# A change to a kernel

A Trainium2 kernel in Tile for eight cores. Each change is traced through the code before it is run; then its result is given, and at the end why.

## The inputs

From the reference program:

~~~python
kernel_name = 'mk_prb_d1_jaxref_r4_d96c4e'
~~~

The reference program's inputs, by name, type and shape, before any split over the cores:

~~~text
L0_attn_x: bfloat16 [8, 512, 256]
L0_attn_Wg: bfloat16 [256, 256]
L0_attn_bg: bfloat16 [256]
L0_attn_Wv: bfloat16 [256, 256]
L0_attn_bv: bfloat16 [256]
L0_attn_Wd: bfloat16 [256, 256]
L0_attn_bd: bfloat16 [256]
L0_ffn_Wg: bfloat16 [8, 256]
L0_ffn_bg: bfloat16 [8]
L0_ffn_bias: bfloat16 [8]
L0_ffn_W1: bfloat16 [8, 1024, 256]
L0_ffn_b1: bfloat16 [8, 1024]
L0_ffn_W2: bfloat16 [8, 256, 1024]
L0_ffn_b2: bfloat16 [8, 256]
L0_ffn_Ws1: bfloat16 [1024, 256]
L0_ffn_bs1: bfloat16 [1024]
L0_ffn_Ws2: bfloat16 [256, 1024]
L0_ffn_bs2: bfloat16 [256]
~~~

## The kernel

This version passes the check below.

~~~python
from contextlib import ExitStack
import concourse.bass as bass
from concourse import mybir
from concourse.kernels.custom_comms.mesh import tile_mesh_allgather_device
F32 = mybir.dt.float32
BF = mybir.dt.bfloat16
F16 = mybir.dt.float16
I32 = mybir.dt.int32
U32 = mybir.dt.uint32
U16 = mybir.dt.uint16
ACT = mybir.ActivationFunctionType
ALU = mybir.AluOpType
AX = mybir.AxisListType
T, D, H, E = 512, 256, 1024, 8
NT = T // 128
KD = D // 128
HB = H // 128
NOV = 7
NTILE = E + NOV
NSLOT = NTILE * 128
def input_shard_spec():
    return {"L0_attn_x": (("core_a", "core_b", "hbm"), None, None)}
def kernel(tc, ins, outs):
    nc = tc.nc
    ins = {k: v[tuple(slice(None) for _ in v.shape)] for k, v in ins.items()}
    out = outs[0][:, :, :]
    x = ins["L0_attn_x"]
    with (
        ExitStack() as ctx,
        tc.sbuf_pool(name="wts", bufs=1) as wts,
        tc.sbuf_pool(name="const", bufs=1) as cp,
        tc.sbuf_pool(name="work", bufs=1) as wp,
        tc.sbuf_pool(name="stg", bufs=2) as stp,
        tc.sbuf_pool(name="hid", bufs=4) as hid,
        tc.psum_pool(name="pacc", bufs=1) as pacc,
        tc.psum_pool(name="ps", bufs=4) as ps,
        tc.psum_pool(name="psy", bufs=2) as psy,
    ):
        wall = wts.tile([128, E, 4096], BF, name="wall")
        wsh = wts.tile([128, 4096], BF, name="wsh")
        xs = wp.tile([128, NT, D], BF, name="xs")
        xv = x.rearrange("b (t p) d -> p (b t) d", p=128)
        wgr = cp.tile([E, D], BF, name="wgr")
        brt = cp.tile([2, E], BF, name="brt")
        bas = cp.tile([6, 128], BF, name="bas")
        b1r = cp.tile([72, 128], BF, name="b1r")
        b2m = cp.tile([E + 1, D], BF, name="b2m")
        nc.sync.dma_start(out=xs[:, 0:2, :], in_=xv[:, 0:2, :])
        nc.scalar.dma_start(out=xs[:, 2:4, :], in_=xv[:, 2:4, :])
        nc.sync.dma_start(out=wgr[:], in_=ins["L0_ffn_Wg"])
        nc.scalar.preload_act_table(ACT.Sqrt)
        wa = {}
        for n in ("Wg", "Wv", "Wd"):
            w = cp.tile([128, KD, D], BF, name=f"wa_{n}")
            nc.scalar.dma_start(out=w[:], in_=ins[f"L0_attn_{n}"].rearrange("(k p) e -> p k e", p=128))
            wa[n] = w
        def w1v(a):
            return a[:, 0:2048].rearrange("p (k h) -> p k h", k=KD)
        def w2v(a):
            return a[:, 2048:4096].rearrange("p (h d) -> p h d", h=HB)
        nc.sync.dma_start_transpose(out=w1v(wsh), in_=ins["L0_ffn_Ws1"])
        nc.sync.dma_start_transpose(out=w2v(wsh), in_=ins["L0_ffn_Ws2"])
        for e in range(E):
            nc.sync.dma_start_transpose(out=w1v(wall[:, e, :]), in_=ins["L0_ffn_W1"][e])
            nc.sync.dma_start_transpose(out=w2v(wall[:, e, :]), in_=ins["L0_ffn_W2"][e])
        ctx.enter_context(tc.manual_schedule(engines={mybir.EngineType.PE, mybir.EngineType.Activation, mybir.EngineType.DVE, mybir.EngineType.Pool}))
        iot = dict(allow_small_or_imprecise_dtypes=True)
        ones = cp.tile([128, 128], BF, name="ones")
        nc.vector.memset(ones[:], 1.0)
        epst = cp.tile([128, 1], F32, name="epst")
        nc.vector.memset(epst[:], 1e-5)
        mask = wp.tile([128, NT + 1, E], BF, name="mask")
        nc.vector.memset(mask[:], 0.0)
        ext = wp.tile([128, E + 1], F32, name="ext")
        nc.vector.memset(ext[:], 896.0)
        one9 = cp.tile([128, E + 1], F32, name="one9")
        nc.vector.memset(one9[:], 1.0)
        wdb = wp.tile([128, NT, E + 1], BF, name="wdb")
        nc.vector.memset(wdb[:], 1.0)
        ident = cp.tile([128, 128], BF, name="ident")
        nc.gpsimd.memset(ident[:], 1.0)
        nc.gpsimd.affine_select(ident[:], ident[:], pattern=[[-1, 128]], compare_op=ALU.is_equal, fill=0.0, base=0, channel_multiplier=1)
        for j, n in enumerate(("bg", "bias")):
            nc.gpsimd.dma_start(out=brt[j:j + 1, :], in_=ins["L0_ffn_" + n].unsqueeze(0))
        for i, n in enumerate(("bg", "bv", "bd")):
            nc.gpsimd.dma_start(out=bas[2 * i:2 * i + 2, :], in_=ins[f"L0_attn_{n}"].rearrange("(k p) -> k p", p=128))
        io8 = cp.tile([128, 8], F32, name="io8")
        nc.gpsimd.iota(io8[:], pattern=[[1, 8]], base=0, channel_multiplier=0, **iot)
        tri = cp.tile([128, 128], BF, name="tri")
        nc.gpsimd.memset(tri[:], 1.0)
        nc.gpsimd.affine_select(tri[:], tri[:], pattern=[[1, 128]], compare_op=ALU.is_gt, fill=0.0, base=0, channel_multiplier=-1)
        io128 = cp.tile([128, 8], F32, name="io128")
        nc.gpsimd.iota(io128[:], pattern=[[128, 8]], base=0, channel_multiplier=0, **iot)
        nc.gpsimd.dma_start(out=b1r[64:72, :], in_=ins["L0_ffn_bs1"].rearrange("(k p) -> k p", p=128))
        nc.gpsimd.dma_start(out=b1r[0:64, :], in_=ins["L0_ffn_b1"].rearrange("e (k p) -> (e k) p", p=128))
        iolo = cp.tile([128, 8, 16], F16, name="iolo")
        nc.gpsimd.iota(iolo[:], pattern=[[0, 8], [1, 16]], base=0, channel_multiplier=0, **iot)
        iorow = cp.tile([128, T], F16, name="iorow")
        nc.gpsimd.iota(iorow[:], pattern=[[1, T]], base=0, channel_multiplier=0, **iot)
        io16 = cp.tile([128, NSLOT // 16], F16, name="io16")
        nc.gpsimd.iota(io16[:], pattern=[[16, NSLOT // 16]], base=0, channel_multiplier=0, **iot)
        tok2 = cp.tile([128, 2, NT], F32, name="tok2")
        nc.gpsimd.iota(tok2[:], pattern=[[0, 2], [256, NT]], base=0, channel_multiplier=2, **iot)
        tokid = cp.tile([128, 2, NT], F32, name="tokid")
        nc.gpsimd.iota(tokid[:], pattern=[[0, 2], [128, NT]], base=0, channel_multiplier=1, **iot)
        dum = ps.tile([128, T], F32, name="pA")
        for i in range(30):
            nc.tensor.matmul(dum[:, 0:128], ones[:], ones[:], start=True, stop=True)
        st = wp.tile([128, NT, 6], F32, name="st")
        mv = wp.tile([128, NT, 2], F32, name="mv")
        rstd = wp.tile([128, NT], F32, name="rstd")
        xn = wp.tile([128, NT, D], BF, name="xn")
        xT = wp.tile([128, KD, T], BF, name="xT")
        xTi = wp.tile([128, T, KD], BF, name="xTi")
        for hf in range(2):
            th = (2 * hf, 2 * hf + 1)
            for t in th:
                nc.vector.bn_stats(st[:, t, :], xs[:, t, :])
            for t in th:
                nc.vector.bn_aggr(mv[:, t, :], st[:, t, :])
            nc.scalar.activation(rstd[:, th[0]:th[1] + 1], mv[:, th[0]:th[1] + 1, 1], ACT.Sqrt, bias=epst[:])
        wgT = cp.tile([128, KD, E], BF, name="wgT")
        pt = ps.tile([128, KD, E], BF, name="pA")
        for k in range(KD):
            nc.tensor.transpose(pt[:, k, :], wgr[:, k * 128:(k + 1) * 128], ident[0:E, 0:E])
        nc.vector.tensor_copy(wgT[:], pt[:])
        nc.scalar.preload_act_table(ACT.Sigmoid)
        for hf in range(2):
            th = (2 * hf, 2 * hf + 1)
            nc.vector.reciprocal(rstd[:, th[0]:th[1] + 1], rstd[:, th[0]:th[1] + 1])
            for t in th:
                nc.vector.tensor_scalar(xn[:, t, :], xs[:, t, :], mv[:, t, 0:1], rstd[:, t:t + 1], ALU.subtract, ALU.mult)
                pt = ps.tile([128, KD, 128], BF, name="pA")
                for k in range(KD):
                    nc.tensor.transpose(pt[:, k, :], xn[:, t, k * 128:(k + 1) * 128], ident[:])
                nc.vector.tensor_copy(xT[:, :, t * 128:(t + 1) * 128], pt[:])
        nc.gpsimd.tensor_copy(xTi[:].rearrange("p t k -> p k t"), xT[:])
        nc.gpsimd.dma_start(out=b2m[0:E, :], in_=ins["L0_ffn_b2"])
        nc.gpsimd.dma_start(out=b2m[E:E + 1, :], in_=ins["L0_ffn_bs2"].unsqueeze(0))
        baT = cp.tile([128, 6], F32, name="baT")
        pt = ps.tile([128, 6], BF, name="pA")
        nc.tensor.transpose(pt[:], bas[:], ident[0:6, 0:6])
        nc.vector.tensor_copy(baT[:], pt[:])
        sc = wp.tile([128, NT, E], F32, name="sc")
        pr = ps.tile([128, NT, E], F32, name="pA")
        for t in range(NT):
            for kk in range(KD):
                nc.tensor.matmul(pr[:, t, :], xT[:, kk, t * 128:(t + 1) * 128], wgT[:, kk, :], start=kk == 0, stop=False)
            nc.tensor.matmul(pr[:, t, :], ones[0:2, :], brt[:], start=False, stop=True)
        nc.scalar.activation(sc[:], pr[:], ACT.Sigmoid)
        scT = wp.tile([128, KD, T], BF, name="scT")
        sbx = {}
        def proj(k):
            for i, (n, f) in enumerate((("Wg", ACT.Sigmoid), ("Wv", ACT.Tanh), ("Wd", ACT.Sigmoid))):
                pg = ps.tile([128, T], F32, name="pA")
                for kk in range(KD):
                    nc.tensor.matmul(pg[:], wa[n][:, kk, k * 128:(k + 1) * 128], xT[:, kk, :], start=kk == 0, stop=kk == KD - 1)
                s = wp.tile([128, T], F32, name=f"s_{n}{k}")
                nc.scalar.activation(s[:], pg[:], f, bias=baT[:, 2 * i + k:2 * i + k + 1])
                sbx[n, k] = s
            nc.gpsimd.tensor_mul(sbx["Wg", k][:], sbx["Wg", k][:], sbx["Wv", k][:])
        def scan(k):
            nc.vector.tensor_scalar(sbx["Wd", k][:], sbx["Wd", k][:], 0.998, 0.001, ALU.mult, ALU.add)
            nc.vector.tensor_tensor_scan(scT[:, k, :], sbx["Wd", k][:], sbx["Wg", k][:], 0.0, ALU.mult, ALU.add)
        mx = wp.tile([128, NT, 8], F32, name="mx")
        ix = wp.tile([128, NT, 8], U32, name="ix")
        for t in range(NT):
            nc.vector.max(mx[:, t, :], sc[:, t, :])
        for t in range(NT):
            nc.vector.max_index(ix[:, t, :], mx[:, t, :], sc[:, t, :])
        oh = wp.tile([128, 2, NT, E], BF, name="oh")
        nc.vector.tensor_tensor(
            oh[:].rearrange("p k t e -> p t k e"),
            io8[:].unsqueeze(1).unsqueeze(1).to_broadcast([128, NT, 2, E]),
            ix[:, :, 0:2].unsqueeze(3).to_broadcast([128, NT, 2, E]),
            ALU.is_equal,
        )
        nc.vector.tensor_add(mask[:, 0:NT, :], oh[:, 0], oh[:, 1])
        proj(0)
        prk = psy.tile([128, NT + 1, E], F32, name="py")
        nc.tensor.matmul(prk[:], tri[:], mask[:], start=True, stop=False)
        for s in range(1, NT + 1):
            nc.tensor.matmul(prk[:, s:NT + 1, :], ones[:], mask[:, 0:NT + 1 - s, :], start=False, stop=s == NT)
        proj(1)
        nc.scalar.preload_act_table(ACT.Gelu)
        rank = prk[:, 0:NT, :]
        exi = wp.tile([128, E], I32, name="exi")
        nc.vector.tensor_scalar(exi[:], prk[:, NT, :], -129.0, -128.0, ALU.add, ALU.max)
        V = wp.tile([128, NT, E], F32, name="V")
        nc.vector.tensor_tensor(V[:], rank, io128[:].unsqueeze(1).to_broadcast([128, NT, E]), ALU.add)
        nc.vector.tensor_scalar(exi[:], exi[:], -128, None, ALU.bitwise_and)
        nc.vector.tensor_copy(ext[:, 1:E + 1], exi[:])
        exc = wp.tile([128, E + 1], F32, name="exc")
        nc.vector.tensor_tensor_scan(exc[:], one9[:], ext[:], 0.0, ALU.mult, ALU.add)
        sl = wp.tile([128, NT, E], F32, name="sl")
        nc.vector.scalar_tensor_tensor(sl[:], rank, 127.5, exc[:, 0:E].unsqueeze(1).to_broadcast([128, NT, E]), ALU.is_gt, ALU.mult)
        nc.vector.tensor_add(sl[:], sl[:], V[:])
        sp = wp.tile([128, 2, NT, E], F32, name="sp")
        nc.vector.tensor_tensor(sp[:], oh[:], sl[:].unsqueeze(1).to_broadcast([128, 2, NT, E]), ALU.mult)
        si = wp.tile([128, 8], I32, name="si")
        sf = wp.tile([128, 8], F32, name="sf")
        nc.vector.tensor_reduce(sf[:], sp[:].rearrange("p k t e -> p (k t) e"), AX.X, ALU.add)
        nc.vector.tensor_copy(si[:], sf[:])
        sb = wp.tile([128, 4, 8], I32, name="sb")
        nc.vector.tensor_scalar(sb[:, 0, :], si[:], 15, None, ALU.bitwise_and)
        nc.vector.tensor_scalar(sb[:, 1, :], si[:], -16, None, ALU.bitwise_and)
        nc.vector.tensor_scalar(sb[:, 2, :], si[:], 127, None, ALU.bitwise_and)
        nc.vector.tensor_scalar(sb[:, 3, :], si[:], 7, None, ALU.arith_shift_right)
        sbf = wp.tile([128, 4, 8], F32, name="sbf")
        nc.vector.tensor_copy(sbf[:], sb[:])
        lo16 = wp.tile([128, 8, 128], F16, name="lo16")
        hi16 = wp.tile([128, 8, NSLOT // 16], F16, name="hi16")
        lo128 = wp.tile([128, 8, 128], F16, name="lo128")
        lo16s = wp.tile([128, 8, 16], F16, name="lo16s")
        nc.vector.tensor_tensor(lo16s[:], iolo[:], sbf[:, 0, :].unsqueeze(2).to_broadcast([128, 8, 16]), ALU.is_equal)
        nc.vector.tensor_tensor(lo16s[:], lo16s[:], tok2[:].rearrange("p k t -> p (k t)").unsqueeze(2).to_broadcast([128, 8, 16]), ALU.mult)
        nc.vector.tensor_copy(lo16[:].rearrange("p c (r l) -> p c r l", r=8), lo16s[:].unsqueeze(2).to_broadcast([128, 8, 8, 16]))
        for c in range(8):
            nc.vector.tensor_scalar(hi16[:, c, :], io16[:], sbf[:, 1, c:c + 1], None, ALU.is_equal)
        b1T = cp.tile([128, 72], F32, name="b1T")
        pt = ps.tile([128, 72], BF, name="pA")
        nc.tensor.transpose(pt[:], b1r[:], ident[0:72, 0:72])
        nc.scalar.copy(b1T[:], pt[:])
        hTs = wp.tile([128, HB, T], BF, name="hTs")
        def sh1(hb):
            ph = ps.tile([128, T], F32, name="pA")
            for kk in range(KD):
                nc.tensor.matmul(ph[:], w1v(wsh)[:, kk, hb * 128:(hb + 1) * 128], xT[:, kk, :], start=kk == 0, stop=kk == KD - 1)
            nc.scalar.activation(hTs[:, hb, :], ph[:], ACT.Gelu, bias=b1T[:, 64 + hb:65 + hb])
        acc = pacc.tile([128, NT, D], F32, name="acc")
        for t in range(0, NT, 2):
            nc.tensor.matmul(acc[:, t:t + 2, :], ident[:], xs[:, t:t + 2, :], start=True, stop=False, skip_group_check=True)
        def sh2(hb):
            for t in range(NT):
                nc.tensor.matmul(acc[:, t, :], hTs[:, hb, t * 128:(t + 1) * 128], w2v(wsh)[:, hb, :], start=False, stop=False, skip_group_check=True)
        for hb in range(6):
            sh1(hb)
            if hb >= 2:
                sh2(hb - 2)
        pix = psy.tile([128, NSLOT // 16], F32, name="py")
        for c in range(8):
            nc.tensor.matmul(pix[:], lo16[:, c, :], hi16[:, c, :], start=c == 0, stop=c == 7)
        idx = wp.tile([128, NSLOT // 16], U16, name="idx")
        nc.vector.tensor_copy(idx[:], pix[:])
        xgs = []
        for s0 in range(0, NSLOT, 512):
            n = min(512, NSLOT - s0)
            xg = wp.tile([128, 512, KD], BF, name=f"xg{s0}")
            nc.gpsimd.indirect_copy(xg[:, 0:n, :], xTi[:], idx[:, s0 // 16:(s0 + n) // 16], i_know_this_is_slow=True)
            xgs.append(xg)
        for hb in range(6, HB):
            sh1(hb)
            sh2(hb - 2)
        tkf = tokid[:].rearrange("p k t -> p (k t)")
        for c in range(8):
            nc.vector.tensor_scalar(lo128[:, c, :], iorow[:, 0:128], sbf[:, 2, c:c + 1], None, ALU.is_equal)
        h128 = wp.tile([128, 8, NTILE], F32, name="h128")
        nc.vector.tensor_tensor(h128[:], iorow[:, 0:NTILE].unsqueeze(1).to_broadcast([128, 8, NTILE]), sbf[:, 3, :].unsqueeze(2).to_broadcast([128, 8, NTILE]), ALU.is_equal)
        hw = wp.tile([128, 8, 2, NTILE], F16, name="hw")
        nc.vector.tensor_tensor(hw[:, :, 0, :], h128[:], tkf.unsqueeze(2).to_broadcast([128, 8, NTILE]), ALU.mult)
        for k in range(2):
            nc.vector.tensor_tensor(hw[:, 4 * k:4 * k + 4, 1, :], h128[:, 4 * k:4 * k + 4, :], mx[:, :, k:k + 1].to_broadcast([128, NT, NTILE]), ALU.mult)
        wd = wp.tile([128, 2, NT, E], F32, name="wd")
        for k in range(2):
            nc.vector.tensor_tensor(wd[:, k], oh[:, k], mx[:, :, k:k + 1].to_broadcast([128, NT, E]), ALU.mult)
        nc.vector.tensor_add(wdb[:, :, 0:E], wd[:, 0], wd[:, 1])
        ptw = psy.tile([128, 2, NTILE], F32, name="py")
        for c in range(8):
            nc.tensor.matmul(ptw[:], lo128[:, c, :], hw[:, c, :, :], start=c == 0, stop=c == 7)
        tw = wp.tile([128, 2, NTILE], F32, name="tw")
        nc.vector.tensor_copy(tw[:], ptw[:])
        wtT = wp.tile([E + 1, NT, 128], BF, name="wtT")
        pt = psy.tile([E + 1, NT, 128], BF, name="py")
        for t in range(NT):
            nc.tensor.transpose(pt[:, t, :], wdb[:, t, :], ident[:])
        nc.vector.tensor_copy(wtT[:], pt[:])
        eo = wp.tile([128, NOV, E], F32, name="eo")
        ovb = cp.tile([128, NOV, E], F32, name="ovb")
        nc.gpsimd.iota(ovb[:], pattern=[[128, NOV], [-128, E]], base=768, channel_multiplier=0, **iot)
        nc.vector.tensor_tensor(eo[:], ovb[:], exc[:, 1:E + 1].unsqueeze(1).to_broadcast([128, NOV, E]), ALU.is_ge)
        eov = wp.tile([128, NOV], F32, name="eov")
        nc.vector.tensor_reduce(eov[:], eo[:], AX.X, ALU.add)
        eoi = wp.tile([128, NOV], I32, name="eoi")
        nc.vector.tensor_scalar(eoi[:], eov[:], 7.0, None, ALU.min)
        for k in range(KD):
            scan(k)
        for hb in range(HB - 2, HB):
            sh2(hb)
        def rest():
            for t in range(NT):
                for k in range(KD):
                    nc.tensor.matmul(acc[:, t, k * 128:(k + 1) * 128], scT[:, k, t * 128:(t + 1) * 128], ident[:], start=False, stop=False, skip_group_check=True)
                nc.tensor.matmul(acc[:, t, :], wtT[:, t, :], b2m[:], start=False, stop=False, skip_group_check=True)
        state = {}
        def first(j):
            if j < E:
                w = wall[:, j, :]
                bcol = b1T[:, 8 * j:8 * j + 8]
            else:
                r = nc.vector.value_load(eoi[0:1, j - E:j - E + 1], min_val=0, max_val=E - 1)
                w = stp.tile([128, 4096], BF, name="wstg")
                nc.vector.tensor_copy(w[:], wall[:, bass.ds(r, 1), :].rearrange("p a b -> p (a b)"))
                bcol = stp.tile([128, 8], F32, name="bstg")
                nc.vector.tensor_copy(bcol[:], b1T[:, bass.ds(r * 8, 8)])
            sw = hid.tile([128, T], BF, name="sw")
            nc.vector.tensor_scalar(sw[:], iorow[:], tw[:, 0, j:j + 1], tw[:, 1, j:j + 1], ALU.is_equal, ALU.mult)
            hT = hid.tile([128, HB, 128], BF, name="hT")
            xg = xgs[j // 4]
            s0 = (j % 4) * 128
            for half in range(2):
                ph = ps.tile([128, 4, 128], F32, name="pA")
                for q in range(4):
                    hb = half * 4 + q
                    for kk in range(KD):
                        nc.tensor.matmul(ph[:, q, :], w1v(w)[:, kk, hb * 128:(hb + 1) * 128], xg[:, s0:s0 + 128, kk], start=kk == 0, stop=kk == KD - 1)
                for q in range(4):
                    hb = half * 4 + q
                    nc.scalar.activation(hT[:, hb, :], ph[:, q, :], ACT.Gelu, bias=bcol[:, hb:hb + 1])
            state[j] = [w, sw, hT]
        def second(j):
            w, sw, hT = state[j]
            py = psy.tile([128, D], F32, name="py")
            for hb in range(HB):
                nc.tensor.matmul(py[:], hT[:, hb, :], w2v(w)[:, hb, :], start=hb == 0, stop=hb == HB - 1)
            y = hid.tile([128, D], BF, name="y")
            nc.vector.tensor_copy(y[:], py[:])
            state[j].append(y)
        def combine(j):
            w, sw, hT, y = state[j]
            for t in range(NT):
                nc.tensor.matmul(acc[:, t, :], sw[:, t * 128:(t + 1) * 128], y[:], start=False, stop=j == NTILE - 1, skip_group_check=True)
        for j in range(NTILE):
            first(j)
            if j == 1:
                rest()
            if j >= 2:
                combine(j - 2)
            if j >= 1:
                second(j - 1)
        combine(NTILE - 2)
        second(NTILE - 1)
        combine(NTILE - 1)
        mine = wp.tile([128, NT, D], BF, name="mine")
        nc.vector.tensor_copy(mine[:, 0:2, :], acc[:, 0:2, :])
        nc.scalar.copy(mine[:, 2:4, :], acc[:, 2:4, :])
        every = wp.tile([128, 8, NT * D], BF, name="every")
        tile_mesh_allgather_device(tc, every[:], mine[:].rearrange("p t d -> p (t d)"), "R p f -> S p R f", replica_groups=[list(range(8))])
        nc.sync.dma_start(out=out.rearrange("b (t p) d -> p b t d", p=128), in_=every[:].rearrange("p b (t d) -> p b t d", t=NT))
~~~

## The check

Each version is built for the chip and then run in the instruction-level simulator with its race detector on. The run must end, and the outputs must be finite and agree with the reference within bounds. A version can fail by a data race, a semaphore race, a deadlock, NaN or inf, wrong values, a read of memory that it has not written, or a refusal by the build. The simulator fills memory that was never written with NaN and refuses most reads of bytes that still belong to an earlier tile. Tile gives a tile its slot at its first write; tiles of one tag take their slots in the order in which the code first writes them, while other ready work may be reordered; a deadlock over slots is found when the kernel is built.

## Change 1, to the kernel above

~~~diff
--- before.py
+++ after.py
@@ -16,6 +16,7 @@
 KD = D // 128
 HB = H // 128
 NOV = 7
+NUNC = 4
 NTILE = E + NOV
 NSLOT = NTILE * 128
 def input_shard_spec():
@@ -30,7 +31,6 @@
         tc.sbuf_pool(name="wts", bufs=1) as wts,
         tc.sbuf_pool(name="const", bufs=1) as cp,
         tc.sbuf_pool(name="work", bufs=1) as wp,
-        tc.sbuf_pool(name="stg", bufs=2) as stp,
         tc.sbuf_pool(name="hid", bufs=4) as hid,
         tc.psum_pool(name="pacc", bufs=1) as pacc,
         tc.psum_pool(name="ps", bufs=4) as ps,
@@ -103,9 +103,13 @@
         nc.gpsimd.iota(tok2[:], pattern=[[0, 2], [256, NT]], base=0, channel_multiplier=2, **iot)
         tokid = cp.tile([128, 2, NT], F32, name="tokid")
         nc.gpsimd.iota(tokid[:], pattern=[[0, 2], [128, NT]], base=0, channel_multiplier=1, **iot)
-        dum = ps.tile([128, T], F32, name="pA")
-        for i in range(30):
-            nc.tensor.matmul(dum[:, 0:128], ones[:], ones[:], start=True, stop=True)
+        ovb = cp.tile([128, NOV, E], F32, name="ovb")
+        nc.gpsimd.iota(ovb[:], pattern=[[128, NOV], [-128, E]], base=768, channel_multiplier=0, **iot)
+        dum = psy.tile([128, 128], F32, name="py")
+        def warm(n):
+            for _ in range(n):
+                nc.tensor.matmul(dum[:], ones[:], ones[:], start=True, stop=True)
+        warm(42)
         st = wp.tile([128, NT, 6], F32, name="st")
         mv = wp.tile([128, NT, 2], F32, name="mv")
         rstd = wp.tile([128, NT], F32, name="rstd")
@@ -125,15 +129,25 @@
             nc.tensor.transpose(pt[:, k, :], wgr[:, k * 128:(k + 1) * 128], ident[0:E, 0:E])
         nc.vector.tensor_copy(wgT[:], pt[:])
         nc.scalar.preload_act_table(ACT.Sigmoid)
-        for hf in range(2):
-            th = (2 * hf, 2 * hf + 1)
-            nc.vector.reciprocal(rstd[:, th[0]:th[1] + 1], rstd[:, th[0]:th[1] + 1])
-            for t in th:
-                nc.vector.tensor_scalar(xn[:, t, :], xs[:, t, :], mv[:, t, 0:1], rstd[:, t:t + 1], ALU.subtract, ALU.mult)
-                pt = ps.tile([128, KD, 128], BF, name="pA")
-                for k in range(KD):
-                    nc.tensor.transpose(pt[:, k, :], xn[:, t, k * 128:(k + 1) * 128], ident[:])
-                nc.vector.tensor_copy(xT[:, :, t * 128:(t + 1) * 128], pt[:])
+        pts = [ps.tile([128, KD, 128], BF, name="pA") for _ in range(NT)]
+        def norm(t):
+            nc.vector.tensor_scalar(xn[:, t, :], xs[:, t, :], mv[:, t, 0:1], rstd[:, t:t + 1], ALU.subtract, ALU.mult)
+            for k in range(KD):
+                nc.tensor.transpose(pts[t][:, k, :], xn[:, t, k * 128:(k + 1) * 128], ident[:])
+        nc.vector.reciprocal(rstd[:, 0:2], rstd[:, 0:2])
+        norm(0)
+        warm(4)
+        norm(1)
+        warm(6)
+        nc.vector.reciprocal(rstd[:, 2:4], rstd[:, 2:4])
+        norm(2)
+        warm(4)
+        nc.vector.tensor_copy(xT[:, :, 0:128], pts[0][:])
+        norm(3)
+        nc.scalar.copy(xT[:, :, 256:384], pts[2][:])
+        nc.vector.tensor_copy(xT[:, :, 128:256], pts[1][:])
+        nc.scalar.copy(xT[:, :, 384:512], pts[3][:])
+        warm(4)
         nc.gpsimd.tensor_copy(xTi[:].rearrange("p t k -> p k t"), xT[:])
         nc.gpsimd.dma_start(out=b2m[0:E, :], in_=ins["L0_ffn_b2"])
         nc.gpsimd.dma_start(out=b2m[E:E + 1, :], in_=ins["L0_ffn_bs2"].unsqueeze(0))
@@ -159,8 +173,8 @@
                 nc.scalar.activation(s[:], pg[:], f, bias=baT[:, 2 * i + k:2 * i + k + 1])
                 sbx[n, k] = s
             nc.gpsimd.tensor_mul(sbx["Wg", k][:], sbx["Wg", k][:], sbx["Wv", k][:])
+            nc.gpsimd.tensor_scalar(sbx["Wd", k][:], sbx["Wd", k][:], 0.998, 0.001, ALU.mult, ALU.add)
         def scan(k):
-            nc.vector.tensor_scalar(sbx["Wd", k][:], sbx["Wd", k][:], 0.998, 0.001, ALU.mult, ALU.add)
             nc.vector.tensor_tensor_scan(scT[:, k, :], sbx["Wd", k][:], sbx["Wg", k][:], 0.0, ALU.mult, ALU.add)
         mx = wp.tile([128, NT, 8], F32, name="mx")
         ix = wp.tile([128, NT, 8], U32, name="ix")
@@ -275,13 +289,12 @@
             nc.tensor.transpose(pt[:, t, :], wdb[:, t, :], ident[:])
         nc.vector.tensor_copy(wtT[:], pt[:])
         eo = wp.tile([128, NOV, E], F32, name="eo")
-        ovb = cp.tile([128, NOV, E], F32, name="ovb")
-        nc.gpsimd.iota(ovb[:], pattern=[[128, NOV], [-128, E]], base=768, channel_multiplier=0, **iot)
         nc.vector.tensor_tensor(eo[:], ovb[:], exc[:, 1:E + 1].unsqueeze(1).to_broadcast([128, NOV, E]), ALU.is_ge)
         eov = wp.tile([128, NOV], F32, name="eov")
         nc.vector.tensor_reduce(eov[:], eo[:], AX.X, ALU.add)
-        eoi = wp.tile([128, NOV], I32, name="eoi")
-        nc.vector.tensor_scalar(eoi[:], eov[:], 7.0, None, ALU.min)
+        eoi = wp.tile([128, NOV + 1], I32, name="eoi")
+        nc.vector.tensor_scalar(eoi[:, 0:NOV], eov[:], 7.0, None, ALU.min)
+        nc.vector.tensor_copy(eoi[:, NOV:NOV + 1], exc[:, E:E + 1])
         for k in range(KD):
             scan(k)
         for hb in range(HB - 2, HB):
@@ -292,16 +305,19 @@
                     nc.tensor.matmul(acc[:, t, k * 128:(k + 1) * 128], scT[:, k, t * 128:(t + 1) * 128], ident[:], start=False, stop=False, skip_group_check=True)
                 nc.tensor.matmul(acc[:, t, :], wtT[:, t, :], b2m[:], start=False, stop=False, skip_group_check=True)
         state = {}
+        stg = [wp.tile([128, 4096], BF, name=f"stg{i}") for i in range(NUNC)]
+        bstg = [wp.tile([128, 8], F32, name=f"bstg{i}") for i in range(NUNC)]
+        def stage(i):
+            r = nc.vector.value_load(eoi[0:1, i:i + 1], min_val=0, max_val=E - 1)
+            nc.vector.tensor_copy(stg[i % NUNC][:], wall[:, bass.ds(r, 1), :].rearrange("p a b -> p (a b)"))
+            nc.vector.tensor_copy(bstg[i % NUNC][:], b1T[:, bass.ds(r * 8, 8)])
         def first(j):
             if j < E:
                 w = wall[:, j, :]
                 bcol = b1T[:, 8 * j:8 * j + 8]
             else:
-                r = nc.vector.value_load(eoi[0:1, j - E:j - E + 1], min_val=0, max_val=E - 1)
-                w = stp.tile([128, 4096], BF, name="wstg")
-                nc.vector.tensor_copy(w[:], wall[:, bass.ds(r, 1), :].rearrange("p a b -> p (a b)"))
-                bcol = stp.tile([128, 8], F32, name="bstg")
-                nc.vector.tensor_copy(bcol[:], b1T[:, bass.ds(r * 8, 8)])
+                w = stg[(j - E) % NUNC]
+                bcol = bstg[(j - E) % NUNC]
             sw = hid.tile([128, T], BF, name="sw")
             nc.vector.tensor_scalar(sw[:], iorow[:], tw[:, 0, j:j + 1], tw[:, 1, j:j + 1], ALU.is_equal, ALU.mult)
             hT = hid.tile([128, HB, 128], BF, name="hT")
@@ -328,18 +344,29 @@
         def combine(j):
             w, sw, hT, y = state[j]
             for t in range(NT):
-                nc.tensor.matmul(acc[:, t, :], sw[:, t * 128:(t + 1) * 128], y[:], start=False, stop=j == NTILE - 1, skip_group_check=True)
-        for j in range(NTILE):
+                nc.tensor.matmul(acc[:, t, :], sw[:, t * 128:(t + 1) * 128], y[:], start=False, stop=j == E + NUNC - 1, skip_group_check=True)
+        last = E + NUNC - 1
+        for j in range(last + 1):
             first(j)
-            if j == 1:
+            if j == 2:
                 rest()
+                nov = nc.values_load(eoi[0:1, NOV:NOV + 1], engines=(mybir.EngineType.PE, mybir.EngineType.Activation, mybir.EngineType.DVE), min_val=-128, max_val=768)
+            if j >= E - 1 and j < last:
+                stage(j - E + 1)
+            if j == last:
+                with tc.If(nov > 128 * NUNC - 128):
+                    for i in range(NUNC, NOV):
+                        stage(i)
+                        first(E + i)
+                        second(E + i)
+                        combine(E + i)
             if j >= 2:
                 combine(j - 2)
             if j >= 1:
                 second(j - 1)
-        combine(NTILE - 2)
-        second(NTILE - 1)
-        combine(NTILE - 1)
+        combine(last - 1)
+        second(last)
+        combine(last)
         mine = wp.tile([128, NT, D], BF, name="mine")
         nc.vector.tensor_copy(mine[:, 0:2, :], acc[:, 0:2, :])
         nc.scalar.copy(mine[:, 2:4, :], acc[:, 2:4, :])
~~~

### Trace

1. The hunks in order.
- `NUNC = 4` is added.
- The pool `stg` (2 buffers of `wstg`, `bstg`) goes.
- `ovb` and its iota move up.
- `dum` moves from tag `pA` to tag `py`, and `warm(n)` is added.
- The norm loop becomes `norm(t)` with four live `pA` tiles `pts`; two `xT` copies go to ScalarE.
- The 0.998/0.001 step moves from VectorE to GpSimd.
- `eoi` grows to 8 columns, column 7 copied from `exc[:, E:E + 1]`.
- Four fixed `stg{i}`/`bstg{i}` tiles in `work`, filled by `stage(i)`.
- Tiles 8 to 11 run unconditionally; 12 to 14 run inside `tc.If(nov > 128 * NUNC - 128)`.

2. PSUM. `acc` is 4 x 256 fp32 = 4 KiB, two banks; `pA` four, `py` two: eight, unchanged. `dum` takes one `py` slot and `prk` the other. `pix` needs a slot after that; the last `warm(4)` precedes it on TensorE, so `dum` can be released. This closes.

3. Do four live `pts` exhaust `pA`? The `wgT` transpose tile holds one slot; `pts[0]` to `pts[2]` take the other three, and `pts[3]` takes the first after `tensor_copy(wgT[:], pt[:])`, which is earlier on VectorE. The next `pA` tile, for `baT`, waits for the copy of `pts[0]`, which waits only for `norm(0)`. On VectorE the order is norm 2, copy 0, norm 3, copy 1. ScalarE copies `pts[2]` and `pts[3]`. No cycle forms. Each tile has its own bank, so ScalarE and VectorE reads do not meet in one bank.

4. All of `xT` is written: columns 0:128, 256:384, 128:256, 384:512. `rstd[:, 2:4]` has its reciprocal before `norm(2)`. `scalar.copy` runs after the Sigmoid preload; the Trainium skill's ScalarE page says copy is filler in every set.

5. `nc.gpsimd.tensor_scalar` works on an SBUF fp32 tile, not PSUM, so the engine may touch it. It follows the Sigmoid activation and precedes `scan(k)`; both are tracked tile accesses. `ovb` keeps its pattern and is written before `eo`.

6. Space grows by 32768 + 128 - 16384 - 64 bytes, about 16 KiB, so a total is needed. `wts` 73728. `const` about 7.5 KiB. `work` without staging: `xs`, `xn`, `xT`, `xTi`, `scT` 10240; six `s_` tiles 12288; one-hot tiles 6272; `hTs` 8192; `xg` 8192; `mine`, `every` 18432; the rest near 5 KiB. Staging is 32896, `hid` 14336. The sum is about 192 KiB, some 16 KiB below the 208 KiB usable.

7. Is `nov` right? With count c, `exi` is 128*(ceil(c/128) - 2), floored at -128. So `exc[E]` = -128 + 128*N for N overflow tiles, and N is at most 7, giving 768: the declared range. The condition `nov > 384` means N of 5 or more. With N = 4 the value is 384 and tiles 12 to 14 hold zero weights, so skipping them loses nothing. The load names PE, Activation and DVE, exactly the engines of the body.

8. Ordinary staging. At j=7 `stage(0)` fills `stg[0]`; j=8 `first(8)` reads it. At j=8, 9, 10 come stages 1, 2, 3. At j=11 no plain stage runs. Every staged tile is written before its `first`, and unconditionally each is written once.

9. Slots inside the If. At j=11, live `sw` are 9, 10, 11, since `combine(9)` comes after the If. One of four is free and `first(12)` takes it; `combine(12)` inside the body frees it for 13, then 14. Tile allocates from free slots, so no wait on `combine(9)` is needed. Live `hT` are 10 and 11, live `y` is 9; both tags have room. `pA` and `py` tiles made in the body are also consumed there.

10. What does the body overwrite? `stage(4)` writes `stg[0]`, whose last reader `second(8)` ran at j=9. `stage(5)` writes `stg[1]`, whose last reader `second(9)` ran at j=10. `stage(6)` writes `stg[2]`, the weights of tile 10. `first(10)` has run, but `second(10)` is issued after the If in iteration 11 (`second(j - 1)`) and reads `w2v(w)` of that same `stg[2]`. It then multiplies tile 10's hidden values by the W2 of `eoi[6]`. Program order makes this an ordered read after the overwrite, so it is neither a race nor a deadlock; it gives finite wrong rows.

11. When does step 10 bite? Only if a core has N of at least 5, and then unless `eoi[2]` and `eoi[6]` name the same expert. There are 1024 assignments over 8 experts, a mean of 128, so near balance about four experts exceed 128 and N is near 4. A core with N = 5 is plausible, but the printed lines do not give the routing counts. If N = 5, tile 10 holds only the tokens of one expert past rank 127, perhaps few, though all their W2 products would be wrong. The constant 4 fits a count taken from the inputs, which would leave the branch untaken.

12. Accumulation. `combine` keeps `start=False`, and `stop` moves to j=11, the last issued. Body combines have stop False and precede it. `acc` is read only after `combine(last)`.

13. The only fault found is conditional: `stage(6)` replacing `stg[2]` before `second(10)`. It needs five or more overflow tiles on some core; all else closes. The riskiest new access if the branch stays untaken is the staged read in `first(11)`, closed by `stage(3)` at j=10. The forecast leans to a pass, with wrong values the main alternative.

Verdict before the run: it passes the check (chance of passing: 62 in 100).

### Result

The version deadlocked.

~~~text
concourse.bass_interp.DeadlockException: Deadlock detected!
Tile sw_1133 (needed by I-1121, BassTileConditionalBlock from kernel.py::357) is waiting for a slot of tag 'sw' (without tag= or offset=, a tile's tag is its name) of pool 'hid' (bufs=4); only 3 of that tag's slots are held (by sw_1037, sw_1092, sw_982), but this control-flow block can't start until as many are free as its body uses.
If the tiles on a line above must be live at the same time, raise bufs= for their tag or give some of them another tag.
Core 0, ins I-1287, InstMatmult from kernel.py::347 deadlocked waiting for instruction I-1284, InstMatmult from kernel.py::347 to start in instruction I-1287
Core 0, ins I-1287, InstMatmult from kernel.py::347 deadlocked waiting for instruction I-1286, InstMatmult from kernel.py::347 to start in instruction I-1287
Core 0, ins I-1287, InstMatmult from kernel.py::347 deadlocked waiting for instruction I-1121, BassTileConditionalBlock from kernel.py::357 to start in instruction I-1287
Core 0, ins I-1289, InstMatmult from kernel.py::347 deadlocked waiting for instruction I-1286, InstMatmult from /op
~~~

## Trying a fix

The message says that the conditional block I-1121 cannot start: `sw_1133` needs a slot of tag `sw` in `hid`, three of four are held by `sw_982`, `sw_1037` and `sw_1092`, and the block wants beforehand as many free as its body uses. At j=11 these are likely the tiles of 9, 10 and 11. The body makes three `sw`, three `hT` and three `y`. Only `combine(9)`, `combine(10)` and `combine(11)` release the held three, and all follow the block in program order. Step 9 overlooked this whole-block demand. The placement under `if j == last:` sets it off. The cut list has I-1287, at line 347, waiting for I-1121. A repair needs three free slots per tag. After `second(last)` only `sw` and `y` of 11 are held; that also cures step 10's overwrite, since `second(10)` has then read `stg[2]`.

~~~diff
--- before.py
+++ after.py
@@ -354,11 +354,4 @@
             if j >= E - 1 and j < last:
                 stage(j - E + 1)
-            if j == last:
-                with tc.If(nov > 128 * NUNC - 128):
-                    for i in range(NUNC, NOV):
-                        stage(i)
-                        first(E + i)
-                        second(E + i)
-                        combine(E + i)
             if j >= 2:
                 combine(j - 2)
@@ -367,4 +360,10 @@
         combine(last - 1)
         second(last)
+        with tc.If(nov > 128 * NUNC - 128):
+            for i in range(NUNC, NOV):
+                stage(i)
+                first(E + i)
+                second(E + i)
+                combine(E + i)
         combine(last)
         mine = wp.tile([128, NT, D], BF, name="mine")
~~~

Before the moved block, `combine(10)` and `second(11)` have been issued, so three slots of `sw` and `y` and four of `hT` are free, enough for three body iterations. No `pA` or `py` tile stays live across it. `combine(last)` still carries the final `stop`. Space is unchanged. The remaining risks are a block demand above three, the six `pA` and three `py` tiles inside the body, and a later fault that the deadlock hid. Chance of passing: 82 in 100.

The patched version passed the check.

The run confirms that the block can start from its new place; it does not show that any core takes the branch, and the patched version was not run on a chip. The patch cures the fault and keeps the change. It gives up the place for overflow work ahead of `combine(9)`, `second(10)` and the later tail. "A repair needs three free slots per tag" is too wide: `py` has only two.

## Why change 1 failed

Tile's message states the deciding rule: a control-flow block "can't start until as many are free as its body uses". A `combine(12)` inside the body cannot help the block to start. The `tc.manual_schedule` call covers PE, so a combine written after the block stays behind it, and a slot that such a combine frees comes too late.

Before the change there was no block. Each `first(j)` asked for one `sw` slot while only tiles j-1 and j-2 were held, and `combine(j - 2)` came before the next `first`.

`hT` was tight as well: tiles 10 and 11 left two slots for the body's three tiles. `y` had exactly three free.

On a chip. The build stops while the instructions are being ordered, so no program exists and nothing reaches a chip.

The trace in hindsight. Step 9 went wrong. It counted the live tiles correctly ("live `sw` are 9, 10, 11"), then treated the body as straight-line code and closed with "no wait on `combine(9)` is needed". "both tags have room" was not checked against the body's three tiles either. Step 13's "all else closes" rests on step 9 and falls with it; this deadlock does not depend on whether any core takes the branch.

Step 10's second fault is real in the code of change 1: `stage(6)` fills `stg[2]` before `second(10)` reads it. It bites when a core takes the branch, unless `eoi[2]` and `eoi[6]` name one expert. In the patched version `second(10)` and `second(11)` both precede the block, so by the code no staged weights are replaced before their last read. No run tests this separately, since no output shows a core with five overflow tiles.

To carry over. When tiles are allocated inside a control-flow block such as `tc.If`, compare the tiles of each tag that the body writes with the slots free when the block starts, and where they are more, check whether a tile from outside holds a slot whose release is written after the block and stays behind it, as on an engine held to program order. More tiles than slots is not a fault by itself: the patched version's body still writes six `pA` tiles with four slots and three `py` tiles with two, all made and consumed inside the block.
